# A change to a kernel

A Trainium2 kernel in raw Bass. Each change is traced through the code before it is run; then its result is given, and at the end why.

## The inputs

From the reference program:

~~~python
kernel_name = 'mk_conv_attn_hybrid_d4_conv_nhwc384_r4_16881e'
~~~

The reference program's inputs, by name, type and shape:

~~~text
x: float32 [16, 16, 16, 96]
L0_conv_ln1_w: float32 [96]
L0_conv_ln1_b: float32 [96]
L0_conv_qkv_w: float32 [96, 288]
L0_conv_qkv_b: float32 [288]
L0_conv_proj_w: float32 [96, 96]
L0_conv_proj_b: float32 [96]
L0_conv_rpb_table: float32 [225, 12]
L0_conv_ln2_w: float32 [96]
L0_conv_ln2_b: float32 [96]
L0_conv_mlp_w1: float32 [96, 384]
L0_conv_mlp_b1: float32 [384]
L0_conv_mlp_w2: float32 [384, 96]
L0_conv_mlp_b2: float32 [96]
L1_conv_n1_g: float32 [96]
L1_conv_n1_b: float32 [96]
L1_conv_w_in: float32 [96, 192]
L1_conv_b_in: float32 [192]
L1_conv_k_conv: float32 [3, 3, 1, 192]
L1_conv_on_g: float32 [192]
L1_conv_on_b: float32 [192]
L1_conv_w_out: float32 [192, 96]
L1_conv_b_out: float32 [96]
L1_conv_n2_g: float32 [96]
L1_conv_n2_b: float32 [96]
L1_conv_w1: float32 [96, 384]
L1_conv_b1: float32 [384]
L1_conv_w2: float32 [384, 96]
L1_conv_b2: float32 [96]
L2_attn_Wqkv: float32 [96, 1152]
L2_attn_Wproj: float32 [384, 96]
L2_attn_bproj: float32 [96]
L2_ffn_W1: float32 [384, 96]
L2_ffn_b1: float32 [384]
L2_ffn_W2: float32 [96, 384]
L2_ffn_b2: float32 [96]
L3_attn_Wk: float32 [96, 96]
L3_attn_Wq: float32 [96, 96]
L3_attn_Wv: float32 [96, 96]
L3_attn_Wp: float32 [96, 96]
L3_attn_bp: float32 [96]
L3_ffn_gate_w: float32 [96, 4]
L3_ffn_gate_b: float32 [4]
L3_ffn_w1: float32 [4, 96, 384]
L3_ffn_b1: float32 [4, 384]
L3_ffn_w2: float32 [4, 384, 96]
L3_ffn_b2: float32 [4, 96]
~~~

## The kernel

This version passes the check below. Parts that the changes do not touch are left out, as marked.

~~~python
from contextlib import ExitStack
import numpy as np
import concourse.bass as bass
from concourse import mybir
F32 = mybir.dt.float32
BF16 = mybir.dt.bfloat16
ALU = mybir.AluOpType
ACT = mybir.ActivationFunctionType
AX = mybir.AxisListType
P = 128
IMAGES = 16
SIDE = 16
TOK = SIDE * SIDE
C = 96
# ... lines 15 to 19 left out
WTOK = WS * WS
H0 = 12
D0 = C // H0
CI = 2 * C
# ... lines 24 to 30 left out
GT = 2 * GIMG
# ... lines 32 to 50 left out
    def sb(self, name, shape, dt=F32, ctx=None):
        return (ctx or self.ctx).enter_context(self.nc.sbuf_tensor(name, shape, dt))
# ... lines 53 to 79 left out
def halves(pe, out, weights, moving, **flags):
    for i in range(2):
        columns = slice(64 * i, 64 * i + 64)
        last = pe.matmul(out[columns], weights[:, columns], moving, **flags)
    return last
# ... lines 85 to 88 left out
def normalise(pool, k, s, n, count, y, bias, free, tiles=None):
    if tiles is None and isinstance(n, int) and n == 0:
        for i, name in enumerate(("var", "centred", "rstd", "y") + (() if bias is None else ("xb",))):
# ... lines 92 to 108 left out
    if bias is not None:
        pool.tensor_tensor(x, x, bias[:, None, :].broadcast_to([P, count, C]), ALU.add).then_inc(s["xb"], 1)
def next_first_step(pool, k, s, steps):
    count, bias = k.next_norm
    pool.wait_ge(s["mv"], 4)
    normalise(pool, k, s, steps, count, k.Y[0][:, 0:count, :], bias, steps, 0)
# ... lines 115 to 122 left out
        last = dve.bn_stats(k.stats[:, t, :], k.X[:, bass.ds(n * count + t, 1), :])
# ... lines 124 to 132 left out
        last = dve.bn_aggr(k.aggr[:, t, :], k.stats[:, t, :])
# ... lines 134 to 140 left out
BF_SEMS = LN_SEMS + "tw twe T hT up h am bc1 ar1 c1 clip gelu down z am2 bc2 ar2 c2 zc top0 inv0 top1 inv1"
CA_SEMS = LN_SEMS + "init cmask pad T hT ab abe vt v sc nm zt aug st exp av otr rec nrm ote pj oc bt"
EX_SEMS = LN_SEMS + "T hT gl gate exp up gelu down acc g3 g4 g5 st"
def setup(k, bank, a):
    nc = k.nc
    s = k.sems("set", "x0 x1 x2 x3 w wr pad ones bv bvwp bp cst bias bn ag mv")
    sb = k.sb
    k.X = sb("X", [P, TILES, C])
    k.MV = sb("MV", [P, TILES, 2])
    k.ident = sb("ident", [P, P])
# ... lines 151 to 160 left out
    k.hT = [sb(f"hT{i}", [C, 512]) for i in range(2)]
# ... lines 162 to 171 left out
    k.wqkv0 = weight("w_qkv0", [P, 3 * C], a["L0_conv_qkv_w"], lambda t: t[0:C, :])
# ... lines 173 to 176 left out
    k.wp0 = weight("w_p0", [C, C], a["L0_conv_proj_w"])
# ... lines 178 to 194 left out
    loads.append((k.ident[:], a["ident"]))
# ... lines 196 to 200 left out
    k.win = sb("w_in", [C, 2 * P])
    loads.append((k.win[:, 0:CI], a["L1_conv_w_in"]))
    loads.append((k.win[:, CI:2 * P], a["L1_conv_w_in"][:, P:CI]))
    k.bin, k.ong, k.onb = sb("b_in", [P, 2]), sb("on_g", [P, 2]), sb("on_b", [P, 2])
    k.kconv, k.wout = sb("k_conv", [P, 2, 9]), sb("w_out", [P, 2, C])
    k.stack2 = weight("stack2", [P, CI - P], a["stack2"])
    for j, p0, channels in ((0, 0, slice(0, P)), (1, 0, slice(P, CI)), (1, CI - P, slice(P, CI))):
# ... lines 208 to 211 left out
        loads.append((k.wout[rows, j, :], a["L1_conv_w_out"][channels]))
    k.bout = row("b_out", a["L1_conv_b_out"])
    k.mixer = weight("mixer", [P, 2, TOK], a["mixer"].rearrange("(j p) t -> p j t", p=P))
# ... lines 215 to 218 left out
    for part, t in enumerate((k.wq2, k.wk2)):
        for p in range(PAIRS2):
            base = part * H2 * D2 + p * 2 * D2
# ... lines 222 to 251 left out
    k.part = sb("f_part", [P, 2, GROUPS])
# ... lines 253 to 262 left out
    def gpsimd(pool):
        pool.memset(k.eps[:], LN_EPS).then_inc(k.started, 1)
        pool.memset(k.minus_half[:], -0.5)
        for t in (k.wq2, k.wk2, k.wp2, k.wk3, k.wp3, k.part, k.ones):
# ... lines 267 to 271 left out
        pool.tensor_copy(k.identb[:], k.ident[:])
# ... lines 273 to 275 left out
        pool.tensor_copy(k.bias0[:].rearrange("p h k -> p k h"), bias0r[:, ::-1, :]).then_inc(s["bias"], 1)
        yield
    def tensor(pe):
        pe.wait_ge(s["w"], 16 * len(first))
        pe.wait_ge(s["bv"], 1)
        pe.matmul(bank[2][:, 0:C], bv0_wide[:], k.wp0[:], start=True, stop=True).then_inc(s["bvwp"], 1)
# ... lines 282 to 291 left out
    def vector(dve):
        dve.memset(k.wqkv0[C:P, :], 0.0).then_inc(s["pad"], 1)
# ... lines 294 to 304 left out
        last = dve.bn_stats(k.stats[:, 6 + t, :], k.X[:, 2 * i + t, None, :])
    last.then_inc(s["bn"], 1)
    dve.wait_ge(s["bn"], i + 1)
    for t in range(2):
        last = dve.bn_aggr(k.MV[:, 2 * i + t, :], k.stats[:, 6 + t, :])
    last.then_inc(s["mv"], 1)
def window_attention(k, bank, begin):
    nc = k.nc
    s = k.sems("wa", LN_SEMS + "late init pad bq T hT qk q kx vp v sc add mx sub exp pt pte av rec a oT oTe pj")
    with ExitStack() as ctx:
        def sb(name, shape, dt=F32):
            return k.sb("wa_" + name, shape, dt, ctx)
        G4 = H0 // 3
        HALVES = 2 * IMAGES
        FIRST, LAST = -4, HALVES + 5
        bqs = sb("bqs", [C, 1])
        h2 = [sb(f"h2{i}", [P, 4, 2, WTOK]) for i in range(2)]
        qT = [sb(f"q{i}", [C, TOK]) for i in range(2)]
        kx = [sb(f"kx{i}", [C, G4, TOK]) for i in range(2)]
        vb = [sb(f"vb{i}", [P, 4, H0 // 2, 2 * D0 + 2]) for i in range(4)]
        S = [sb(f"s{i}", [P, H0, WTOK]) for i in range(4)]
        mx = [sb(f"mx{i}", [P, H0, 1]) for i in range(4)]
        PT = [sb(f"pt{i}", [P, 2, 3, P]) for i in range(2)]
        rec = sb("rec", [P, H0 // 2, 2, 1])
        A = [sb(f"a{i}", [P, 2, C]) for i in range(2)]
        AT = sb("at", [C, TOK])
        scale = float(D0) ** -0.5
        with nc.Block() as block:
            @block.sync
            def _(sp):
                begin.sync(sp)
                for dst, src in k.late:
                    sp.dma_start(dst, src, allow_slow_non_contiguous=True).then_inc(s["late"], 16)
                sp.wait_ge(s["late"], 16 * len(k.late))
            @block.gpsimd
            def _(pool):
                run = begin.gpsimd(pool)
                next(run)
                def norm(n):
                    pool.wait_ge(k.sem["set"]["mv"], n + 1)
                    if n == 0:
                        pool.wait_ge(k.sem["set"]["bp"], 1)
                    normalise(pool, k, s, n, 2, k.Y[n % 2][:, 0:2, :], k.bp0, n - 1, 0 if n == 0 else None)
                norm(0)
                pool.tensor_scalar(bqs[:], k.bq0[:], scale, 0.0, ALU.mult, ALU.add).then_inc(s["bq"], 1)
                norm(1)
                next(run)
                norm(2)
                for u in range(HALVES):
                    if u % 2 == 1 and u // 2 + 3 < IMAGES:
                        norm(u // 2 + 3)
                    pool.wait_ge(s["mx"], u + 1)
                    x = S[u % 4]
                    pool.tensor_tensor(x[:], x[:], mx[u % 4][:].broadcast_to([P, H0, WTOK]), ALU.subtract).then_inc(s["sub"], 1)
                pool.wait_ge(s["late"], 16 * len(k.late))
                next_first_step(pool, k, s, IMAGES)
            @block.tensor
            def _(pe):
                def tokens_t(n):
                    pe.wait_ge(s["y"], n + 1)
                    after(pe, s["hT"], n)
                    after(pe, s["x"], n - 4)
                    for t in range(2):
                        windows = bank[0][0:C, t * P:(t + 1) * P].rearrange("p (v i c) -> p i v c", v=2, i=WS)
                        last = pe.transpose(windows, k.Y[n % 2][:, t, :], k.ident[:])
                    last.then_inc(s["T"], 1)
                def queries_keys(n):
                    pe.wait_ge(s["hT"], n + 1)
                    after(pe, s["v"], n)
                    h = h2[n % 2][:, :, 0, :]
                    pe.matmul(bank[1][0:C, 0:TOK], k.wqkv0[:, 0:C], h, start=True, stop=True)
                    pe.matmul(bank[1][0:C, TOK:2 * TOK], k.wqkv0[:, C:2 * C], h, start=True, stop=True).then_inc(s["qk"], 1)
# ... lines 377 to 383 stand in the diff
                    if t == 0:
                        pe.wait_ge(s["q"], n + 1)
                    after(pe, s["add"], u)
                    if u < 4:
                        keep_warm(pe, k, bank[3][:])
                    for w in range(2):
                        o = (2 * t + w) * WTOK
                        for g in range(3):
                            rows = slice(32 * g, 32 * g + 32)
                            last = pe.matmul(bank[3 + g][w * WTOK:(w + 1) * WTOK, 0:G4 * WTOK], qT[n % 2][rows, o:o + WTOK],
                                             kx[n % 2][rows, :, o:o + WTOK], start=True, stop=True)
                    last.then_inc(s["sc"], 1)
                def probs_t(u, b):
                    pe.wait_ge(s["exp"], u + 1)
                    after(pe, s["pte"], 2 * u - 1 + b)
                    for j in range(3):
                        h = 2 * (3 * b + j)
                        last = pe.transpose(bank[6 - 4 * b][:, j * P:(j + 1) * P],
                                            S[u % 4][:, h:h + 2, :].rearrange("p h k -> p (h k)"), k.ident[:])
                    last.then_inc(s["pt"], 1)
                def attend(u):
                    n, t = u // 2, u % 2
                    after(pe, s["a"], u)
                    if u < 4:
                        keep_warm(pe, k, bank[7][:])
                    pe.wait_ge(s["pte"], 2 * u + 2)
                    pe.wait_ge(s["v"], n + 1)
                    for j in range(H0 // 2):
                        for w in range(2):
                            last = pe.matmul(bank[7][w * WTOK:(w + 1) * WTOK, j * 18:(j + 1) * 18],
                                             PT[u % 2][:, j // 3, j % 3, w * WTOK:(w + 1) * WTOK], vb[n % 4][:, 2 * t + w, j, :],
                                             start=True, stop=True)
                    last.then_inc(s["av"], 1)
                def outputs_t(n):
                    pe.wait_ge(s["a"], 2 * n + 2)
                    pe.wait_ge(s["hT"], min(n + 5, IMAGES))
                    for t in range(2):
                        rows = bank[0][0:C, t * P:(t + 1) * P].rearrange("p (i v c) -> p v i c", i=WS, v=2)
                        last = pe.transpose(rows, A[n % 2][:, t, :], k.ident[:])
                    last.then_inc(s["oT"], 1)
# ... lines 424 to 430 stand in the diff
                pe.wait_ge(s["pad"], 1)
                pe.wait_ge(k.sem["set"]["pad"], 1)
                for u in range(FIRST, LAST + 1):
                    n, odd = u // 2, u % 2 == 1
                    if u < 0:
                        keep_warm(pe, k, bank[3][:], 4)
                    elif u >= HALVES:
                        pe.wait_ge(s["add"], HALVES)
                        keep_warm(pe, k, bank[3][:], 6)
                    if 0 <= u < HALVES:
                        scores(u)
                    if 0 <= u - 2 < HALVES:
                        probs_t(u - 2, 0)
                    if 0 <= u - 2 < HALVES:
                        probs_t(u - 2, 1)
                    if odd and 0 <= n - 2 < IMAGES:
# ... lines 447 to 456 stand in the diff
                        values(n + 1)
            @block.scalar
            def _(act):
                def pt_out(u, b):
                    act.wait_ge(s["pt"], 2 * u + b + 1)
                    if b == 0:
                        after(act, s["av"], u - 1)
                    act.activation(PT[u % 2][:, b, :, :], bank[6 - 4 * b][:, 0:384].rearrange("p (j q) -> p j q", j=3), ACT.Copy).then_inc(s["pte"], 1)
                def exps(u):
                    act.wait_ge(s["sub"], u + 1)
                    act.activation(S[u % 4][:], S[u % 4][:], ACT.Exp).then_inc(s["exp"], 1)
                def out_t(n):
                    act.wait_ge(s["oT"], n + 1)
                    after(act, s["pj"], n)
                    act.activation(AT[:], bank[0][0:C, 0:TOK], ACT.Copy).then_inc(s["oTe"], 1)
                def tokens(n):
                    act.wait_ge(s["T"], n + 1)
                    after(act, s["vp"], n - 1)
                    act.activation(h2[n % 2][0:C], bank[0][0:C, 0:TOK].rearrange("p (v k) -> p v k", v=4)[:, :, None, :].broadcast_to([C, 4, 2, WTOK]),
                                   ACT.Identity, bias=k.b1[:], scale=k.g1[:]).then_inc(s["hT"], 1)
                def queries(n):
                    act.wait_ge(s["kx"], n + 1)
                    after(act, s["sc"], 2 * n - 2)
                    act.activation(qT[n % 2][:], bank[1][0:C, 0:TOK], ACT.Identity, bias=bqs[:], scale=scale).then_inc(s["q"], 1)
                def values(n):
                    act.wait_ge(s["vp"], n + 1)
                    after(act, s["av"], 2 * n - 6)
                    for half in range(2):
                        rows = slice(half * WTOK, (half + 1) * WTOK)
                        src = bank[1][rows, 0:4 * C].rearrange("p (v j i d) -> p v j i d", v=4, i=2, d=D0)
                        last = act.activation(vb[n % 4][rows, :, :, half * D0:(half + 1) * D0], src[:, :, :, half, :], ACT.Copy)
                    last.then_inc(s["v"], 1)
                begin.scalar(act)
                act.wait_ge(s["bq"], 1)
                act.wait_ge(s["pad"], 1)
                for u in range(FIRST, LAST + 1):
                    n, odd = u // 2, u % 2 == 1
                    if odd and 0 <= n + 1 < IMAGES:
                        values(n + 1)
                    if 0 <= u - 2 < HALVES:
                        pt_out(u - 2, 0)
                    if not odd and 0 <= n + 1 < IMAGES:
                        queries(n + 1)
                    if 0 <= u - 1 < HALVES:
                        exps(u - 1)
                    if 0 <= u - 2 < HALVES:
                        pt_out(u - 2, 1)
                    if odd and 0 <= n - 2 < IMAGES:
                        out_t(n - 2)
                    if not odd and n + 2 < IMAGES:
                        tokens(n + 2)
            @block.vector
            def _(dve):
                def heads_out(u):
                    n, t = u // 2, u % 2
                    dve.wait_ge(s["av"], u + 1)
                    if t == 0:
                        after(dve, s["oT"], n - 1)
                    o = bank[7][:, 0:108].rearrange("p (j c) -> p j c", c=18)
                    dve.reciprocal(rec[:], o[:, :, 16:18, None]).then_inc(s["rec"], 1)
                    dve.wait_ge(s["rec"], u + 1)
                    dve.tensor_tensor(A[n % 2][:, t, :].rearrange("p (j i d) -> p j i d", j=H0 // 2, i=2),
                                      o[:, :, 0:16].rearrange("p j (i d) -> p j i d", i=2),
                                      rec[:].broadcast_to([P, H0 // 2, 2, D0]), ALU.mult).then_inc(s["a"], 1)
                def residual(n):
                    dve.wait_ge(s["pj"], n + 1)
                    dve.wait_ge(s["xb"], n + 1)
                    add_new(dve, k, s, n, 2, bank[0][:, 0:2 * C].rearrange("p (t c) -> p t c", t=2))
                def keys_by_head(n):
                    dve.wait_ge(s["qk"], n + 1)
                    after(dve, s["sc"], 2 * n - 2)
# ... lines 528 to 533 left out
                def biased_scores(u):
                    x = S[u % 4]
                    dve.wait_ge(s["sc"], u + 1)
                    if u == 0:
                        dve.wait_ge(k.sem["set"]["bias"], 1)
# ... lines 539 to 550 left out
                for t in h2:
# ... lines 552 to 554 left out
                for u in range(FIRST, LAST + 1):
# ... lines 556 to 558 left out
                    if 0 <= u - 4 < HALVES:
# ... lines 560 to 562 left out
                    if 0 <= u < HALVES:
# ... lines 564 to 569 left out
def mlp(k, bank, prefix, w):
    nc = k.nc
    s = k.sems(prefix, LN_SEMS + "T hT up gelu down")
    steps = TILES // 4
    with ExitStack() as ctx:
        G = [k.sb(f"{prefix}_G{i}", [P, KH, 512], F32, ctx) for i in range(2)]
        with nc.Block() as block:
            @block.gpsimd
            def _(pool):
                k.clear_retired()
                def body(n, slot, first):
                    normalise(pool, k, s, n, 4, k.Y[slot][:, 0:4, :], w["b2"], n - 1)
                pairs(pool, steps, body)
                next_first_step(pool, k, s, steps)
            @block.tensor
            def _(pe):
                def down(n, slot):
                    pe.wait_ge(s["gelu"], KH * (n + 1))
                    after(pe, s["x"], n)
                    for t in range(4):
                        for j in range(KH):
                            last = pe.matmul(bank[7][:, t * C:(t + 1) * C], G[slot][:, j, t * P:(t + 1) * P], w["w2"][:, j, :],
                                             start=(j == 0), stop=(j == KH - 1))
                    last.then_inc(s["down"], 1)
                def body(n, slot, first):
                    pe.wait_ge(s["y"], n + 1)
                    after(pe, s["hT"], n)
                    for t in range(4):
                        last = pe.transpose(bank[6][0:C, t * P:(t + 1) * P], k.Y[slot][:, t, :], k.ident[:])
                    last.then_inc(s["T"], 1)
                    if not first:
                        down(n - 1, 1 - slot)
                    pe.wait_ge(s["hT"], n + 1)
                    after(pe, s["gelu"], KH * (n - 1))
                    for j in range(KH):
                        pe.matmul(bank[3 * slot + j][:], w["w1"][:, j * P:(j + 1) * P], k.hT[slot][:], start=True, stop=True).then_inc(s["up"], 1)
                pairs(pe, steps, body)
                down(steps - 1, 1)
            @block.scalar
            def _(act):
                def body(n, slot, first):
                    after(act, s["down"], n - 1)
                    for j in range(KH):
                        act.wait_ge(s["up"], KH * n + j + 1)
                        act.activation(G[slot][:, j, :], bank[3 * slot + j][:], ACT.Gelu, bias=w["b1"][:, j:j + 1]).then_inc(s["gelu"], 1)
                pairs(act, steps, body)
            @block.vector
            def _(dve):
                def residual(n):
                    dve.wait_ge(s["down"], n + 1)
                    dve.wait_ge(s["xb"], n + 1)
                    add_new(dve, k, s, n, 4, bank[7][:, 0:4 * C].rearrange("p (t c) -> p t c", t=4))
                    statistics(dve, k, s, n, 4, unrolled=False)
                def body(n, slot, first):
                    dve.wait_ge(s["T"], n + 1)
                    after(dve, s["up"], KH * (n - 1))
                    dve.tensor_scalar(k.hT[slot][:], bank[6][0:C, :], w["g"][:], w["b"][:], ALU.mult, ALU.add).then_inc(s["hT"], 1)
                    if not first:
                        residual(n - 1)
                pairs(dve, steps, body)
                residual(steps - 1)
def conv_mixer(k, bank):
    nc = k.nc
    s = k.sems("cm", LN_SEMS + "z T hT in p taps acc1 conv ct loc mix bn2 ag2 va2 rs2 of2 z2 zT zTe out diag init")
    with ExitStack() as ctx:
        def sb(name, shape, dt=F32):
            return k.sb("cm_" + name, shape, dt, ctx)
        NARROW = CI - P
        part = (P, NARROW)
        grid = [sb(f"g{i}", [P, 2, GRID, GRID]) for i in range(2)]
        acc = [sb(f"acc{i}", [P, TOK]) for i in range(2)]
        acc1 = sb("accb", [P, TOK])
        diag = sb("diag", [P, 6, NARROW])
# ... lines 643 to 649 stand in the diff
            @block.gpsimd
            def _(pool):
                k.clear_retired()
# ... lines 653 to 658 stand in the diff
                pool.wait_ge(s["init"], 1)
                low, high = slice(0, NARROW), slice(NARROW, P)
                column = k.kconv[:, 1, :].rearrange("p (y x) -> p x y", x=3)
                for i in range(2):
                    pool.tensor_tensor(diag[low, 3 * i:3 * i + 3, :], k.stack2[low, None, :].broadcast_to([NARROW, 3, NARROW]),
                                       column[low, 2 * i, :, None].broadcast_to([NARROW, 3, NARROW]), ALU.mult).then_inc(s["diag"], 1)
                pool.tensor_tensor(diag[high, 0:3, :], k.stack2[high, None, :].broadcast_to([NARROW, 3, NARROW]),
                                   column[high, 1, :, None].broadcast_to([NARROW, 3, NARROW]), ALU.mult).then_inc(s["diag"], 1)
                pool.memset(diag[high, 3:6, :], 0.0).then_inc(s["diag"], 1)
                pool.wait_ge(s["diag"], 4)
                def rstd2(n):
                    pool.wait_ge(s["ag2"], n + 1)
                    after(pool, s["z2"], n)
                    pool.tensor_tensor(v2[:], ag2[:, :, 1:2], k.eps[:, 0:2, :], ALU.add).then_inc(s["va2"], 1)
                    pool.tensor_scalar(m2[:, :, 0], ag2[:, :, 0], -1.0, 0.0, ALU.mult, ALU.add).then_inc(s["va2"], 1)
                    pool.wait_ge(s["va2"], 2 * n + 2)
                    pool.tensor_tensor(r2[:], v2[:], k.minus_half[:, 0:2, :], ALU.pow).then_inc(s["rs2"], 1)
                    pool.wait_ge(s["rs2"], n + 1)
                    pool.tensor_tensor(o2[:], m2[:], r2[:], ALU.mult).then_inc(s["of2"], 1)
                norm(1, 1)
                for n in range(IMAGES + 1):
                    if n + 2 < IMAGES:
                        norm(n + 2, n % 2)
                    if n >= 1:
                        rstd2(n - 1)
                next_first_step(pool, k, s, IMAGES)
            @block.tensor
            def _(pe):
                def mix(n):
                    pe.wait_ge(s["loc"], n + 1)
# ... lines 689 to 711 stand in the diff
                    after(pe, s["hT"], n)
                    for t in range(2):
                        last = pe.transpose(bank[0][0:C, t * P:(t + 1) * P], k.Y[slot][:, t, :], k.ident[:])
                    last.then_inc(s["T"], 1)
                def widen(n, slot):
# ... lines 717 to 723 stand in the diff
                    after(pe, s["acc1"], n)
                    for i in range(6):
                        y, single = i % 3, i // 3
                        last = pe.matmul(bank[3][64 * (i % 2):64 * (i % 2) + 64, 0:TOK], diag[:, i, :],
                                         grid[slot][:, 1, y:y + SIDE, 2 * single:2 * single + SIDE],
                                         start=(i < 2), stop=(i > 3), skip_group_check=True)
                    last.then_inc(s["taps"], 1)
                def conv_t(n, slot):
                    pe.wait_ge(s["conv"], 9 * (n + 1))
                    pe.wait_ge(s["acc1"], n + 1)
                    after(pe, s["loc"], n)
                    for t in range(2):
                        tok = slice(t * P, (t + 1) * P)
                        pe.transpose(bank[2][:, t * CI:t * CI + P], acc[slot][:, tok], k.ident[:])
                        last = pe.matmul(bank[2][:, t * CI + P:(t + 1) * CI], acc1[:, tok], k.stack2[:], start=True, stop=True)
                    last.then_inc(s["ct"], 1)
                tokens(0, 0)
                widen(0, 0)
                pe.wait_ge(s["diag"], 4)
                for n in range(IMAGES + 2):
# ... lines 744 to 755 stand in the diff
                        out(n - 2)
                    if n < IMAGES:
                        conv_t(n, slot)
            @block.scalar
            def _(act):
                act.wait_ge(s["init"], 1)
                def zt(n):
                    act.wait_ge(s["zT"], n + 1)
                    after(act, s["out"], n)
                    for j in range(2):
                        n_rows = part[j]
                        last = act.activation(ZT[0:n_rows, j, :, :], bank[5][0:n_rows, j * 2 * P:(j + 1) * 2 * P].rearrange("p (t q) -> p t q", t=2),
                                              ACT.Identity, bias=k.onb[0:n_rows, j:j + 1], scale=k.ong[0:n_rows, j:j + 1])
                    last.then_inc(s["zTe"], 1)
                def tokens(n, slot):
                    act.wait_ge(s["T"], n + 1)
                    after(act, s["in"], n - 1)
                    act.activation(k.hT[slot][:, 0:TOK], bank[0][0:C, 0:TOK], ACT.Identity, bias=k.b3[:], scale=k.g3[:]).then_inc(s["hT"], 1)
                def normalised(n):
# ... lines 775 to 781 stand in the diff
                    after(act, s["taps"], n - 1)
                    after(act, s["conv"], 9 * (n - 1))
                    for rows, j, x in ((slice(0, P), 0, 1), (slice(0, NARROW), 1, 1), (slice(NARROW, P), 1, 0)):
                        last = act.activation(grid[slot][rows, j, 1:1 + SIDE, x:x + SIDE],
                                              bank[1][rows, j * TOK:(j + 1) * TOK].rearrange("p (i c) -> p i c", c=SIDE),
                                              ACT.Identity, bias=k.bin[rows, j:j + 1])
                    last.then_inc(s["p"], 1)
                tokens(0, 0)
                widened(0, 0)
                for n in range(IMAGES + 2):
                    slot = n % 2
                    if n >= 2:
                        normalised(n - 2)
                    if n + 1 < IMAGES:
                        tokens(n + 1, 1 - slot)
                    if n >= 2:
                        zt(n - 2)
                    if n < IMAGES:
                        act.wait_ge(s["taps"], n + 1)
                        after(act, s["ct"], n)
                        act.activation(acc1[:], bank[3][:, 0:TOK], ACT.Copy).then_inc(s["acc1"], 1)
                    if n + 1 < IMAGES:
                        widened(n + 1, 1 - slot)
                    if n < IMAGES:
                        act.wait_ge(s["ct"], n + 1)
                        after(act, s["mix"], n)
                        act.activation(loc[:], bank[2][:, 0:2 * CI].rearrange("p (t c) -> p t c", t=2), ACT.Copy).then_inc(s["loc"], 1)
            @block.vector
            def _(dve):
                def norm2(n):
                    dve.wait_ge(s["mix"], n + 1)
                    after(dve, s["va2"], 2 * n)
                    for t in range(2):
                        last = dve.bn_stats(st2[:, t, :], mixed[n % 2][:, t * CI:(t + 1) * CI])
                    last.then_inc(s["bn2"], 1)
                    alone(dve, k)
                    dve.wait_ge(s["bn2"], n + 1)
                    for t in range(2):
                        last = dve.bn_aggr(ag2[:, t, :], st2[:, t, :])
                    last.then_inc(s["ag2"], 1)
                def residual(n):
                    dve.wait_ge(s["out"], n + 1)
                    dve.wait_ge(s["xb"], n + 1)
                    add_and_stats(dve, k, s, n, 2, bank[6][:, 0:2 * C].rearrange("p (t c) -> p t c", t=2))
                def body(n, slot, first, last):
                    dve.wait_ge(s["p"], n + 1)
                    after(dve, s["ct"], n - 1)
                    o = acc[slot][:].rearrange("p (i c) -> p i c", c=SIDE)
                    for tap in range(9):
                        if tap == 1 and n >= 3:
                            residual(n - 3)
                        if tap == 4 and not first:
                            norm2(n - 1)
                        y, x = divmod(tap, 3)
                        src = grid[slot][:, 0, y:y + SIDE, x:x + SIDE]
                        kk = k.kconv[:, 0, tap:tap + 1]
                        if tap == 0:
                            dve.tensor_scalar(o, src, kk, None, ALU.mult).then_inc(s["conv"], 1)
                        else:
                            after(dve, s["conv"], 9 * n + tap)
                            dve.scalar_tensor_tensor(out=o, in0=src, scalar=kk, in1=o, op0=ALU.mult, op1=ALU.add).then_inc(s["conv"], 1)
                in_turn(IMAGES, body)
                residual(IMAGES - 3)
                norm2(IMAGES - 1)
                residual(IMAGES - 2)
                residual(IMAGES - 1)
def centre_weights(pool, k, s):
    pool.wait_ge(s["sum"], 2)
    pool.partition_all_reduce(k.mean[:].rearrange("p i g -> p (i g)"), k.part[:].rearrange("p i g -> p (i g)"), P,
                              bass.bass_isa.ReduceOp.add).then_inc(s["total"], 1)
    pool.wait_ge(s["total"], 1)
    for i, (n, w, cols) in enumerate(((k.g76, k.f1, C), (k.g19, k.f2, HID))):
# ... lines 854 to 858 left out
def full_attention(k, bank):
    nc = k.nc
    s = k.sems("fa", LN_SEMS + "sum total mean centre less sign init pad T hT pj e sc nm zt aug st exp av otr rec nrm ote out")
    with ExitStack() as ctx:
        def sb(name, shape, dt=F32):
            return k.sb("fa_" + name, shape, dt, ctx)
# ... lines 865 to 867 left out
        Z = [sb(f"z{i}", [P, 2, P]) for i in range(2)]
# ... lines 869 to 874 left out
        scale = float(D2) ** -0.5
# ... lines 876 to 878 left out
        with nc.Block() as block:
# ... lines 880 to 895 left out
            def _(pe):
# ... lines 897 to 907 left out
                def maxima_t(v):
                    pe.wait_ge(s["nm"], v + 1)
                    for c in range(2):
                        last = pe.transpose(bank[2 * (v % 2) + c][:, 0:P], Z[v % 2][:, c, :], k.ident[:])
# ... lines 912 to 932 left out
                def out(n):
                    pe.wait_ge(s["ote"], PAIRS2 * (n + 1))
                    pe.wait_ge(s["hT"], min(n + 3, IMAGES))
# ... lines 936 to 940 left out
                def tokens(m):
                    pe.wait_ge(s["y"], m + 1)
                    after(pe, s["e"], 6 * m - 1)
                    for t in range(2):
                        last = pe.transpose(bank[6][0:C, t * P:(t + 1) * P], k.Y[m % 2][:, t, :], k.ident[:])
                    last.then_inc(s["T"], 1)
                def project(m, j, b):
                    if j == 0:
                        pe.wait_ge(s["hT"], m + 1)
                    if j < 4:
                        for i in range(2):
                            w = (k.wq2 if j < 2 else k.wk2)[:, 2 * (j % 2) + i, :, :].rearrange("c h d -> c (h d)")
                            last = pe.matmul(bank[b][:, i * TOK:(i + 1) * TOK], w, k.hT[m % 2][:, 0:TOK], start=True, stop=True)
                    else:
                        last = pe.matmul(bank[b][:, 0:H2 * D2], k.hT[m % 2][:, (j - 4) * P:(j - 3) * P], k.wv2[:], start=True, stop=True)
# ... lines 956 to 995 left out
            def _(act):
# ... lines 997 to 1001 left out
                def tokens(m):
                    act.wait_ge(s["T"], m + 1)
                    after(act, s["pj"], 6 * (m - 1))
                    act.activation(k.hT[m % 2][:, 0:TOK], bank[6][0:C, 0:TOK], ACT.Copy).then_inc(s["hT"], 1)
                def project(m, j, b):
# ... lines 1007 to 1010 left out
                    if j < 2:
                        act.activation(A[m % 2][:, pair, :], bank[b][:].rearrange("p (a b) -> p a b", a=2), ACT.Copy, scale=scale).then_inc(s["e"], 1)
                    elif j < 4:
                        act.activation(B[m % 2][:, pair, :], bank[b][:].rearrange("p (a b) -> p a b", a=2), ACT.Identity, bias=k.ones2[:]).then_inc(s["e"], 1)
# ... lines 1015 to 1042 left out
            def _(dve):
                def maxima(v):
# ... lines 1045 to 1047 left out
                    dve.tensor_reduce(Z[v % 2][:].rearrange("p c (i d) -> p i c d", i=2)[:, :, :, D2],
# ... lines 1049 to 1081 left out
                for t in Z + [T2]:
# ... lines 1083 to 1085 left out
                for v in range(UNITS + 2):
# ... lines 1087 to 1089 left out
                    if v in (1, 2):
                        rows, w = ((k.g76, k.f1), (k.g19, k.f2))[v - 1]
                        dve.tensor_reduce(k.part[0:rows, v - 1, :], w[:], AX.X, ALU.add).then_inc(s["sum"], 1)
# ... lines 1093 to 1103 left out
def binary_ffn(k, bank, ctx, nxt):
    s = k.sem["bf"]
    def sb(name, shape, dt=F32):
        return k.sb("bf_" + name, shape, dt, ctx)
    w1T = sb("w1T", [C, HID])
    w2T = sb("w2T", [P, KH, C])
    hT = sb("hT", [C, GT * P])
    H = [sb(f"H{i}", [P, KH, GT * P]) for i in range(2)]
    Z = sb("Z", [P, GT, C])
# ... lines 1113 to 1133 left out
    def tensor(pe):
        def up(g):
            pe.wait_ge(s["hT"], g + 1)
            for j in range(KH):
                for i in range(2):
                    u = 2 * j + i
                    after(pe, s["h"], 6 * g + u - 3)
                    pe.matmul(bank[2 + u % 4][:, 0:half], w1T[:, j * P:(j + 1) * P], hT[:, i * half:(i + 1) * half], start=True, stop=True).then_inc(s["up"], 1)
# ... lines 1142 to 1150 left out
        def tokens(g):
            pe.wait_ge(s["y"], g + 1)
            after(pe, s["hT"], g)
            for t in range(GT):
                last = pe.transpose(bank[t // 3][0:C, (t % 3) * P:(t % 3 + 1) * P], k.Y[g % 2][:, t, :], k.ident[:])
            last.then_inc(s["T"], 1)
        def spread(i, b):
            return pe.matmul(bank[b][:, half:half + P], am[:, i:i + 1].broadcast_to([P, P]), k.ident[:], start=True, stop=True)
        for g in range(GROUPS):
            last = pe.transpose(bank[1][0:C, g * k.g76:(g + 1) * k.g76], k.f1[:, g, :], k.ident[0:k.g76, 0:k.g76])
            for j in range(KH):
                last = pe.transpose(bank[2][:, j * P + g * k.g19:j * P + (g + 1) * k.g19], k.f2[:, g, j * P:(j + 1) * P], k.ident[0:k.g19, 0:k.g19])
# ... lines 1163 to 1188 left out
    def scalar(act):
        def tokens(g):
            act.wait_ge(s["T"], g + 1)
            after(act, s["up"], 6 * g)
            for i in range(2):
                last = act.activation(hT[:, i * half:(i + 1) * half], bank[i][0:C, 0:half], ACT.Copy)
            last.then_inc(s["hT"], 1)
        tokens(0)
        run = nxt.scalar(act)
        for g in range(GROUPS):
            after(act, s["down"], g - 1)
            for j in range(KH):
                for i in range(2):
                    u = 2 * j + i
                    act.wait_ge(s["up"], 6 * g + u + 1)
                    act.activation(H[g % 2][:, j, i * half:(i + 1) * half], bank[2 + u % 4][:, 0:half], ACT.Identity, bias=k.fb1[:, j:j + 1]).then_inc(s["h"], 1)
# ... lines 1205 to 1208 left out
            for j in range(KH):
                act.wait_ge(s["clip"], KH * g + j + 1)
                act.activation(H[g % 2][:, j, :], H[g % 2][:, j, :], ACT.Gelu, scale=cc[:, 0, 0:1]).then_inc(s["gelu"], 1)
        for _ in run:
            pass
    def vector(dve):
# ... lines 1215 to 1232 left out
        def output(g):
            dve.wait_ge(s["down"], g + 1)
            after(dve, s["x"], g)
            for b in range(2):
                dve.tensor_tensor(Z[:, 3 * b:3 * b + 3, :], bank[6 + b][:, 0:3 * C].rearrange("p (t c) -> p t c", t=3),
# ... lines 1238 to 1240 left out
            dve.tensor_reduce(am[:, 1:2], Z[:], AX.XY, ALU.max, apply_absolute_value=True).then_inc(s["am2"], 1)
        def quantised_output(g):
# ... lines 1243 to 1246 left out
            dve.tensor_scalar(Z[:], Z[:], cc[:, 1, 1:2], cc[:, 1, 2:3], ALU.min, ALU.max).then_inc(s["zc"], 1)
# ... lines 1248 to 1250 left out
            dve.scalar_tensor_tensor(out=x, in0=Z[:], scalar=cc[:, 1, 0:1], in1=x, op0=ALU.mult, op1=ALU.add).then_inc(s["x"], 1)
# ... lines 1252 to 1266 left out
def causal_attention(k, bank, ctx, nxt):
# ... lines 1268 to 1274 left out
    def sb(name, shape, dt=F32):
        return k.sb("ca_" + name, shape, dt, ctx)
# ... lines 1277 to 1279 left out
    Z = [sb(f"z{i}", [P, 2, P]) for i in range(2)]
# ... lines 1281 to 1310 left out
    def tensor(pe):
# ... lines 1312 to 1350 left out
        def maxima_t(u):
            pe.wait_ge(s["nm"], u + 1)
            for c in range(2):
                last = pe.transpose(bank[2 * (u % 2) + c][:, 3 * P:4 * P], Z[u % 2][:, c, :], k.ident[:])
# ... lines 1355 to 1368 left out
        def tokens(m, i):
# ... lines 1370 to 1375 left out
            for t in range(4):
                last = pe.transpose(bank[(5 if m else 0) + i][0:C, t * P:(t + 1) * P], k.Y[m % 2][:, 4 * i + t, :], k.ident[:])
            last.then_inc(s["T"], 1)
        def project(m, q, b, i):
            if q == 0 and i == 0:
                pe.wait_ge(s["hT"], 2 * m + 2)
            g = 2 * (q % 3) + i
            w = k.wqv3 if q < 3 else k.wk3
            for j in range(NJ):
                last = pe.matmul(bank[b][strip(j), i * TOK:(i + 1) * TOK], w[:, g, :], k.hT[j // 2][:, j % 2 * TOK:(j % 2 + 1) * TOK],
# ... lines 1386 to 1388 left out
        def value_rows(m, q, b):
            for i in range(4):
                last = pe.transpose(bank[b][:, i * P:(i + 1) * P], A[m % 2][:, (4 * q + i) * P:(4 * q + i + 1) * P], k.ident[:])
# ... lines 1392 to 1404 left out
        def out_t(n, half):
            pe.wait_ge(s["oc"], NJ * (n + 1))
            for jj in range(2):
                for t in range(2):
                    last = pe.transpose(bank[6 + half][:, (2 * jj + t) * C:(2 * jj + t + 1) * C], OC[:, 2 * half + jj, t * P:(t + 1) * P], k.ident[0:C, 0:C])
# ... lines 1410 to 1490 left out
    def scalar(act):
# ... lines 1492 to 1496 left out
        def tokens(m, i):
            act.wait_ge(s["T"], 2 * m + i + 1)
            after(act, s["ab"], 6 * m)
            act.activation(k.hT[i][:], bank[(5 if m else 0) + i][0:C, :], ACT.Copy).then_inc(s["hT"], 1)
        def project(m, q, b):
# ... lines 1502 to 1507 left out
            if q < 3:
                act.activation(dst, src, ACT.Copy, scale=k.rows3[:, 0:1]).then_inc(s["abe"], 1)
            else:
                act.activation(dst, src, ACT.Identity, bias=k.rows3[:, 1:2]).then_inc(s["abe"], 1)
# ... lines 1512 to 1557 left out
    def vector(dve):
        def maxima(u):
# ... lines 1560 to 1562 left out
            for c in range(2):
                dst = Z[p][:, c, :].rearrange("p (j d) -> p j d", d=32)[:, 2 * p:2 * p + 2, D3]
# ... lines 1565 to 1592 left out
        for t in Z + [T2]:
# ... lines 1594 to 1622 left out
def experts(k, bank, ctx, out):
# ... lines 1624 to 1630 left out
    def sb(name, shape, dt=F32):
        return k.sb("ex_" + name, shape, dt, ctx)
    L = [sb(f"L{i}", [P, 4, EXPERTS]) for i in range(2)]
    one = sb("one", [P, 4, 1])
# ... lines 1635 to 1641 left out
    def gpsimd(pool):
        def bias(n, slot):
# ... lines 1644 to 1666 left out
        for n, slot, first, last in order:
            if not last:
                norm(n + 1, 1 - slot)
            bias(n, slot)
        yield
    def tensor(pe):
        def tokens(n, slot):
            pe.wait_ge(s["y"], n + 1)
            after(pe, s["hT"], n)
            if n < 2:
                pe.wait_ge(prev["x"], 6 + 2 * n)
            for t in range(4):
                last = pe.transpose(bank[6][0:C, t * P:(t + 1) * P], k.Y[slot][:, t, :], k.ident[:])
            last.then_inc(s["T"], 1)
        def gate(n, slot):
            pe.wait_ge(s["hT"], n + 1)
            after(pe, s["gate"], GATE * (n - 1) + 1)
            for t in range(4):
                last = pe.matmul(bank[7][:, t * EXPERTS:(t + 1) * EXPERTS], k.hT[slot][:, t * P:(t + 1) * P], k.gw[:], start=True, stop=True)
            last.then_inc(s["gl"], 1)
        def up(n, e, slot):
            for j in range(KH):
                v = KH * e + j
                after(pe, s["gelu"], UP * n + v + 1 - NB)
                pe.matmul(bank[v % NB][:], k.ew1[:, e, j * P:(j + 1) * P], k.hT[slot][:], start=True, stop=True).then_inc(s["up"], 1)
# ... lines 1692 to 1709 left out
        for n, slot, first, last in order:
# ... lines 1711 to 1722 left out
    def scalar(act):
        def tokens(n, slot):
# ... lines 1725 to 1727 left out
            act.activation(k.hT[slot][:], bank[6][0:C, :], ACT.Copy).then_inc(s["hT"], 1)
# ... lines 1729 to 1731 left out
        def gelus(n, e):
            u = EXPERTS * n + e
            after(act, s["down"], u - 1)
            for j in range(KH):
                act.wait_ge(s["up"], KH * u + j + 1)
                act.activation(G[e % 2][:, j, :], bank[(KH * e + j) % NB][:], ACT.Gelu, bias=k.eb1[:, e, j:j + 1]).then_inc(s["gelu"], 1)
# ... lines 1738 to 1743 left out
        for n, slot, first, last in order:
# ... lines 1745 to 1807 left out
        for n, slot, first, last in order:
# ... lines 1809 to 1830 left out
        k.banks = ctx.enter_context(nc.psum_tensor("bank", [P, 8, 512], F32))
        bank = [k.banks[:, i, :] for i in range(8)]
# ... lines 1833 to 1864 left out
def constants():
# ... lines 1866 to 1870 left out
    mixer = np.eye(TOK) + 0.25 * (np.kron(eye, scan) + np.kron(scan, eye))
    return {
        "ident": np.eye(P, dtype=f),
        "mixer": mixer.astype(f),
        "stack2": np.tile(np.eye(CI - P, dtype=f), (2, 1)),
# ... lines 1876 to 1895 left out
~~~

## The check

Each version is built for the chip and then run in the instruction-level simulator with its race detector on. The run must end, and the outputs must be finite and agree with the reference within bounds. A version can fail by a data race, a semaphore race, a deadlock, NaN or inf, wrong values, a read of memory that it has not written, or a refusal by the build. The simulator fills memory that was never written with NaN and refuses most reads of bytes that still belong to an earlier tile.

## Change 1, to the kernel above

~~~diff
--- before.py
+++ after.py
@@ -377,7 +377,7 @@
                 def values(n):
                     pe.wait_ge(s["q"], n + 1)
                     for w in range(4):
-                        last = halves(pe, bank[1][:, w * C:(w + 1) * C], h2[n % 2][:, w, :, :].rearrange("p i k -> p (i k)"), k.wqkv0[:, 2 * C:3 * C], start=True, stop=True)
+                        last = pe.matmul(bank[1][:, w * C:(w + 1) * C], h2[n % 2][:, w, :, :].rearrange("p i k -> p (i k)"), k.wqkv0[:, 2 * C:3 * C], start=True, stop=True)
                     last.then_inc(s["vp"], 1)
                 def scores(u):
                     n, t = u // 2, u % 2
@@ -424,7 +424,7 @@
                 def project(n):
                     pe.wait_ge(s["oTe"], n + 1)
                     for t in range(2):
-                        last = halves(pe, bank[0][:, t * C:(t + 1) * C], AT[:, t * P:(t + 1) * P], k.wp0[:], start=True, stop=True)
+                        last = pe.matmul(bank[0][:, t * C:(t + 1) * C], AT[:, t * P:(t + 1) * P], k.wp0[:], start=True, stop=True)
                     last.then_inc(s["pj"], 1)
                 begin.tensor(pe)
                 keep_warm(pe, k, bank[3][:], 16)
@@ -447,10 +447,10 @@
                         outputs_t(n - 2)
                     if odd and n + 2 < IMAGES:
                         queries_keys(n + 2)
+                    if 0 <= u - 3 < HALVES:
+                        attend(u - 3)
                     if not odd and n + 2 < IMAGES:
                         tokens_t(n + 2)
-                    if 0 <= u - 3 < HALVES:
-                        attend(u - 3)
                     if odd and 0 <= n - 2 < IMAGES:
                         project(n - 2)
                     elif not odd and 0 <= n + 1 < IMAGES:
@@ -643,7 +643,7 @@
         loc = sb("loc", [P, 2, CI])
         st2, ag2 = sb("st2", [P, 2, 6]), sb("ag2", [P, 2, 2])
         v2, r2, m2, o2 = (sb(f"{name}2", [P, 2, 1]) for name in "vrmo")
-        Z = sb("z", [P, 2, CI])
+        Z = sb("z", [P, 2, 2 * P])
         ZT = sb("zT", [P, 2, 2, P])
         mixed = (bank[7], bank[4])
         with nc.Block() as block:
@@ -653,6 +653,8 @@
                 def norm(n, slot):
                     normalise(pool, k, s, n, 2, k.Y[slot][:, 0:2, :], k.bout, n - 1)
                 norm(0, 0)
+                pool.memset(Z[:, :, CI:2 * P], 0.0)
+                pool.memset(ZT[:, 1, :, :], 0.0)
                 for i in range(2):
                     last = pool.memset(grid[i][:], 0.0)
                 last.then_inc(s["init"], 1)
@@ -689,23 +691,23 @@
                     after(pe, s["z2"], n - 1)
                     for t in range(2):
                         for j in range(2):
-                            last = pe.matmul(mixed[n % 2][:, t * CI:(t + 1) * CI], k.mixer[:, j, t * P:(t + 1) * P], loc[:, j, :],
-                                             start=(j == 0), stop=(j == 1))
+                            last = halves(pe, mixed[n % 2][:, t * CI:(t + 1) * CI], k.mixer[:, j, t * P:(t + 1) * P], loc[:, j, :],
+                                          start=(j == 0), stop=(j == 1))
                     last.then_inc(s["mix"], 1)
                 def back(n):
                     pe.wait_ge(s["z2"], n + 1)
                     after(pe, s["zTe"], n)
                     for j in range(2):
                         for t in range(2):
-                            last = pe.transpose(bank[5][0:part[j], (2 * j + t) * P:(2 * j + t + 1) * P], Z[:, t, j * P:j * P + part[j]], k.ident[:])
+                            last = pe.transpose(bank[5][:, (2 * j + t) * P:(2 * j + t + 1) * P], Z[:, t, j * P:(j + 1) * P], k.ident[:])
                     last.then_inc(s["zT"], 1)
                 def out(n):
                     pe.wait_ge(s["zTe"], n + 1)
                     after(pe, s["x"], n)
                     for t in range(2):
                         for j in range(2):
-                            last = pe.matmul(bank[6][:, t * C:(t + 1) * C], ZT[0:part[j], j, t, :], k.wout[0:part[j], j, :],
-                                             start=(j == 0), stop=(j == 1))
+                            last = halves(pe, bank[6][:, t * C:(t + 1) * C], ZT[:, j, t, :], k.wout[:, j, :],
+                                          start=(j == 0), stop=(j == 1))
                     last.then_inc(s["out"], 1)
                 def tokens(n, slot):
                     pe.wait_ge(s["y"], n + 1)
@@ -717,7 +719,7 @@
                     pe.wait_ge(s["hT"], n + 1)
                     after(pe, s["p"], n)
                     for j in range(2):
-                        last = pe.matmul(bank[1][:, j * TOK:(j + 1) * TOK], k.win[:, j * P:(j + 1) * P], k.hT[slot][:, 0:TOK], start=True, stop=True)
+                        last = halves(pe, bank[1][:, j * TOK:(j + 1) * TOK], k.win[:, j * P:(j + 1) * P], k.hT[slot][:, 0:TOK], start=True, stop=True)
                     last.then_inc(s["in"], 1)
                 def taps(n, slot):
                     pe.wait_ge(s["p"], n + 1)
@@ -744,12 +746,12 @@
                     slot = n % 2
                     if n + 1 < IMAGES:
                         tokens(n + 1, 1 - slot)
-                    if 1 <= n <= IMAGES:
-                        mix(n - 1)
                     if n >= 2:
                         back(n - 2)
                     if n < IMAGES:
                         taps(n, slot)
+                    if 1 <= n <= IMAGES:
+                        mix(n - 1)
                     if n + 1 < IMAGES:
                         widen(n + 1, 1 - slot)
                     if n >= 2:
@@ -775,7 +777,7 @@
                     act.wait_ge(s["of2"], n + 1)
                     after(act, s["zT"], n)
                     for t in range(2):
-                        last = act.activation(Z[:, t, :], mixed[n % 2][:, t * CI:(t + 1) * CI], ACT.Identity, bias=o2[:, t, :], scale=r2[:, t, :])
+                        last = act.activation(Z[:, t, 0:CI], mixed[n % 2][:, t * CI:(t + 1) * CI], ACT.Identity, bias=o2[:, t, :], scale=r2[:, t, :])
                     last.then_inc(s["z2"], 1)
                 def widened(n, slot):
                     act.wait_ge(s["in"], n + 1)
~~~

### Trace

1. The hunks, in order.
- `values`: four `halves` calls into bank 1 become four full matmuls; `vp` is unchanged.
- `project`: two `halves` calls into bank 0 become full matmuls; `pj` is unchanged.
- Window PE loop: `attend(u - 3)` (bank 7, `av`) moves ahead of `tokens_t(n + 2)` (bank 0, `T`).
- `Z` grows from [P,2,192] to [P,2,256].
- Pool gains two memsets, `Z[:, :, 192:256]` and `ZT[:, 1, :, :]`, ahead of the `init` increment.
- `mix` becomes `halves` into banks 7/4. `back` transposes full 128-column blocks into bank 5. `out` uses `halves` over all 128 rows into bank 6.
- `widen` becomes `halves` into bank 1.
- Conv PE loop: `mix(n - 1)` moves after `back(n - 2)` and `taps(n)`.
- `normalised` writes `Z[:, t, 0:CI]`.

2. `values` and `project` shapes. In `values` the stationary operand is `h2[n % 2][:, w, :, :]` flattened to 128 columns, and the moving operand is `k.wqkv0[:, 2C:3C]`, 96 columns on 128 partitions. The output is 128 x 96 fp32, and w = 3 ends at column 384, inside one bank. The two halves covered the same partitions and columns. `project` takes `AT` [96,128] and `wp0` [96,96], ending at column 192. Every matmul is its own group with `start=True, stop=True`, so a later first-matmul clear disturbs only finished groups. Per the Trainium skill's TensorE page, matmuls complete in program order, so the increment on the last one covers the others.

3. `attend` ahead of `tokens_t`: can it cycle? The two share an iteration only at even u. Take u = 4, n = 2: `attend(1)` waits `a` >= 1, `pte` >= 4 and `v` >= 1. `pte` reaches 4 by `pt_out(1, 1)` in the scalar iteration u = 3, after `probs_t(1, 1)` at PE u = 3. `v` comes from `values(0)`, issued at PE u = -2 and evacuated at scalar u = -1. `a` = 1 comes from `heads_out(0)`, which needs `av` = 1 from `attend(0)` at u = 3. None of these needs `tokens_t(4)`. The vector loop's exact order is left out, but `heads_out` prints only `av` and `oT` waits.

At u = 34, n = 17, `attend(31)` runs and `tokens_t(19)` is skipped by `n + 2 < IMAGES`. At u = -4 to 2 `attend` is absent. The printed waits form no cycle.

4. Did `attend` borrow an order from `tokens_t`? It reads `PT` under `pte` and `vb` under `v`, and it overwrites bank 7 under `after(pe, s["a"], u)`. `tokens_t(n + 2)` overwrites bank 0; the previous use at u = 4 would be `project(-1)`, absent. At u = 10, n = 5, the previous use is `project(2)` at u = 9, and `tokens_t(7)` demands `x` >= 3, so `residual(2)` has read bank 0. Each call carries its own waits.

5. Pads of `Z` and `ZT`. `back` now reads `Z[:, 1, 128:256]` style blocks: for j = 1, columns 128..255. `normalised` writes 0..191 and the pool memset writes 192..255. `out` reads `ZT[:, 1, t, :]` on 128 partitions; `zt` writes rows 0..63 and the memset leaves rows 64..127 zero. For j = 0, `part[0]` is 128 and `zt` writes every row.

Is the memset ordered before the scalar writes? Scalar waits `init` >= 1, and the increment sits on the grid 1 memset, later on the pool queue. The GPSIMD page of the Trainium skill warns that consecutive Pool instructions are no barrier between cores. Here, however, the waiting engine waits on an instruction that completes only when all eight cores have finished it, and each core starts its share only after its share of the earlier ones. So `init` covers both new memsets. PE reaches the pads only through `z2` or `zTe`, raised by scalar after its `init` wait. No unordered access remains.

6. `k.wout[:, j, :]` now reads j = 1 rows 64..127. Zero times NaN would be NaN, so who fills them? The setup loop runs over `(1, CI - P, slice(P, CI))` with p0 = 64, and `loads.append((k.wout[rows, j, :], ...))` stands at loop-body level. The definition of `rows` is left out; with p0 = 64 and 64 channels it fits rows 64..127. The data there is a finite copy multiplied by zero, so the sum is unchanged.

7. `halves` with accumulation. For `mix`, t = 0, the issue order is j0 low, j0 high, j1 low, j1 high. The j0 matmuls start groups on partitions 0..63 and 64..127 of one bank. The PSUM page says a first matmul clears bits over the bank times only the quadrants it writes, and quadrants 0-1 and 2-3 are disjoint. The high start therefore does not clear the low bits, and j1 adds in both. At t = 1 the start clears bits of the finished t = 0 group, whose data stays. `out` behaves the same.

A doubt remains: `taps` interleaves the same two halves and passes `skip_group_check=True`, whereas these calls do not. Whether that check works per partition is not printed, and the Trainium skill does not say. By the hardware rule the groups are independent.

8. `widen` halves: `k.win` columns 128j + 64i, all loaded up to 256, output ending at column 512 of bank 1. Single-matmul groups again.

9. `mix(n - 1)` after `taps(n)`. First trips: n = 0 runs `taps(0)` with no `mix`. At n = 1, `taps(1)` waits `p` >= 2 and `acc1` >= 1. `widened(1)` ran in scalar iteration 0 after `widen(1)` at PE iteration 0. Then `mix(0)` waits `loc` >= 1 from scalar iteration 0, which needs `ct` = 1 from `conv_t(0)`.

Vector body(1) stops at tap 4 in `norm2(0)` for `mix` = 1. Does `taps(1)` depend on that? No: besides `in` >= 2 from `widen(1)`, the waits of `widened(1)` are only `conv` >= 0 and `taps` >= 0.

Middle, n = 5: `back(3)` waits `z2` >= 4, from `normalised(3)`, fed through `rstd2(3)` by `norm2(3)` in body(4), satisfied by `mix(3)` at PE n = 4. `conv_t(5)` waits `conv` >= 54, needing `mix(4)`, issued earlier in the same iteration. Scalar at n = 5 waits `taps` >= 6 before `loc`, and PE supplies it.

Last: n = 16 runs `back(14)`, `mix(15)`, `out(14)`; n = 17 runs `back(15)`, `out(15)`. No cycle.

10. Bank reuse after the move. `mix(4)` overwrites bank 7 once `z2` >= 3, so `normalised(2)` has read it; `norm2(2)`'s read precedes that through `ag2`, `va2`, `rs2` and `of2`. `loc` reuse is held by `after(act, s["mix"], n)`, bank 3 by `acc1`, and bank 5 by `after(pe, s["zTe"], n)`.

11. Space: `Z` grows 512 bytes per partition; the total cannot be formed and the growth is small.

12. Weighing: no fault follows from the printed lines. The riskiest new access is the 128-row read of `ZT` and `wout` at j = 1, closed by the memset ahead of `init` and the p0 = 64 load. The residual risk is a group check on the interleaved halves, then the elided `rows` line. A pass is forecast.

Verdict before the run: it passes the check (chance of passing: 73 in 100).

### Result

The version passed the check. It also gave the right result on a Trainium2 chip.

## Why change 1 passed

A near version failed with a data race:

~~~text
RaceCondition: Serialization hazard (Pool instruction with Q7 core 4 writing SBUF partitions 64-79 then Pool instruction with Q7 core 0 writing SBUF partitions 64-79): the earlier instruction is Pool instruction #187 and engine Pool is only synchronized with Pool instructions through #181 when the current instruction issues; two Q7 cores both reading, or both writing, the same 16 SBUF partitions at the same time can corrupt data and hang the Pool engine (seen on trn2 hardware). Make the Pool engine wait for the earlier instruction's completion before it issues the current one.
Earlier instruction:
[cut]
~~~

From that version to this one:

~~~diff
--- before.py
+++ after.py
@@ -655,5 +655,5 @@
                 norm(0, 0)
                 pool.memset(Z[:, :, CI:2 * P], 0.0)
-                pool.memset(ZT[NARROW:P, 1, :, :], 0.0)
+                pool.memset(ZT[:, 1, :, :], 0.0)
                 for i in range(2):
                     last = pool.memset(grid[i][:], 0.0)
~~~

The weak place is the Pool run ahead of `init`. `pool.memset(Z[:, :, CI:2 * P], 0.0)`, `pool.memset(ZT[:, 1, :, :], 0.0)` and the two `grid` memsets follow one another with no wait. All start at partition 0 and span 128, so core 4 owns partitions 64-79 in each; no two cores share a 16-partition group.

The near version wrote `ZT[NARROW:P, 1, :, :]`, starting at 64. Cores count from the operand's start, so its core 0 wrote 64-79. The message reports core 4 then core 0 on 64-79, with Pool synchronized only through #181 against #187. Likely the pair is the `Z` memset followed by the `ZT` memset; the message gives numbers, not operands. The different tensors do not help: the message states the deciding rule, that two cores must not both write the same 16 partitions at once.

The passing code still has starts at 64: the `diag[high, ...]` instructions. `pool.wait_ge(s["init"], 1)` separates them from the memsets, the preceding `diag[low, ...]` work covers only 0-63, and `pool.wait_ge(s["diag"], 4)` precedes the later start-0 work. Clearing low rows too is harmless: `zt` overwrites them after its `init` wait, and `out` waits on `zTe`.

The trace in hindsight. The forecast was right. Step 5 decided it, but only in part: it cited the missing barrier between cores and closed the scalar and PE readers, yet never asked which core serves which partitions in consecutive Pool instructions, the risk that the full-range operand removes.

Step 4 is false in "the previous use at u = 4 would be `project(-1)`, absent": the previous use of bank 0 is `tokens_t(3)` at u = 2, and `after(pe, s["hT"], n)` with n = 4 guards it.

Step 3 is false in "`heads_out` prints only `av` and `oT` waits": it also prints `dve.wait_ge(s["rec"], u + 1)`, which the `reciprocal` just before it on the same engine raises, so no cycle follows. Step 6 inferred `rows` from a left-out line, and step 3 lacked the vector loop. The pass settles, for this run, the group check left open in step 7 and the finite `wout` rows; the correct chip result supports the grouping there too.

To carry over. When a Pool memset is added beside other Pool work without a wait, compare the start partitions of the neighbouring operands: where the partition ranges overlap, a different start moves the cores onto each other's 16-partition groups, even in unrelated tensors. Starting at 0 to match neighbours that start at 0 keeps the same core on the same group.
